# A change to a kernel

A Trainium2 kernel in raw Bass. Each change is traced through the code before it is run; then its result is given, and at the end why.

## The inputs

From the reference program:

~~~python
kernel_name = 'mk_hybrid_d1_jaxref_r8_982b76'
~~~

The reference program's inputs, by name, type and shape:

~~~text
L0_attn_a_x: float32 [4, 512, 128]
L0_attn_a_Wq: float32 [128, 128]
L0_attn_a_bq: float32 [128]
L0_attn_a_Wk: float32 [128, 128]
L0_attn_a_bk: float32 [128]
L0_attn_a_Wv: float32 [128, 128]
L0_attn_a_bv: float32 [128]
L0_attn_a_Wo: float32 [128, 128]
L0_attn_a_bo: float32 [128]
L0_attn_b_norm_g: float32 [128]
L0_attn_b_norm_b: float32 [128]
L0_attn_b_Wconcept: float32 [128, 128]
L0_attn_b_bconcept: float32 [128]
L0_attn_b_Wcg: float32 [128, 128]
L0_attn_b_bcg: float32 [128]
L0_attn_b_Wfg: float32 [64, 128]
L0_attn_b_bfg: float32 [64]
L0_attn_b_Wtg: float32 [1, 128]
L0_attn_b_btg: float32 [1]
L0_attn_b_Wband: float32 [4, 128]
L0_attn_b_bband: float32 [4]
L0_attn_b_Wsp: float32 [128, 128]
L0_attn_b_freq_importance: float32 [64]
L0_attn_b_log_decay: float32 [64]
L0_attn_b_frequencies: float32 [64]
L0_attn_b_dt: float32 [64]
L0_attn_b_Wgate: float32 [128, 128]
L0_attn_b_bgate: float32 [128]
L0_attn_b_Wfs: float32 [128, 128]
L0_attn_b_output_scale: float32 [1]
L0_attn_b_norm2_g: float32 [128]
L0_attn_b_norm2_b: float32 [128]
L0_attn_b_W1: float32 [512, 128]
L0_attn_b_b1: float32 [512]
L0_attn_b_W2: float32 [128, 512]
L0_attn_b_b2: float32 [128]
L0_ffn_W1: float32 [8, 512, 128]
L0_ffn_W2: float32 [8, 128, 512]
L0_ffn_Wr: float32 [8, 128]
~~~

## The kernel

This version passes the check below. Parts that the changes do not touch are left out, as marked.

~~~python
import math
from contextlib import ExitStack
import concourse.bass as bass
import numpy as np
from concourse import mybir
ALU = mybir.AluOpType
ACT = mybir.ActivationFunctionType
AX = mybir.AxisListType
F32 = mybir.dt.float32
BF16 = mybir.dt.bfloat16
I32 = mybir.dt.int32
U32 = mybir.dt.uint32
P = 128
B, S, D = 4, 512, 128
NT = B * S // P
TPB = S // P
EPS = 1e-5
ROUND = 12582912.0
NE, DFF = 8, 512
FT = DFF // P
NSLOT = (2 * NT * P + NE * (P - 1)) // P
GT = TPB
NG = NT // GT
# ... lines 24 to 26 left out
FIRST = (0, full_tiles(NG - 2), full_tiles(NG - 1), NSLOT)
STAGES = len(STAGE_GROUPS)
REGION = B * S + P
MW_PIECES = 4
ROW = D + 1
class Carver:
    def __init__(self, whole):
        self.whole, self.at = whole, 0
    def take(self, n):
        self.at += n
        return self.whole[:, self.at - n:self.at]
    def make(self, shape, dt=F32):
        a = self.take(math.prod(shape[1:])).bitcast(dt)
        if len(shape) == 3:
            return a.rearrange("p (a b) -> p a b", a=shape[1])
        if len(shape) == 4:
            return a.rearrange("p (a b c) -> p a b c", a=shape[1], b=shape[2])
        return a
class Chain:
    def __init__(self, engine, semaphore, base=0):
        self.engine, self.semaphore, self.count, self.base = engine, semaphore, 0, base
    def did(self, instruction):
        instruction.then_inc(self.semaphore, 1)
        self.count += 1
        return instruction
    def settle(self):
        self.engine.wait_ge(self.semaphore, self.base + self.count)
    def link(self, instruction):
        self.did(instruction)
        self.settle()
# ... lines 57 to 61 left out
    def sem(name):
        made.append(nc.alloc_semaphore(f"{tag}_{name}"))
        return made[-1]
# ... lines 65 to 74 left out
def over_slot_tiles(engine, step, steps=NSLOT + 3, begin=0):
# ... lines 76 to 80 left out
    for i in range(LOOPED, steps):
        step(i, i % 4)
class Router:
    def __init__(self, nc, ctx, c, mw, pads, xs_dram, s_weights):
        def sb(name, shape, dt=F32):
            return ctx.enter_context(nc.sbuf_tensor(f"r_{name}", shape, dt))
        self.c, self.mw, self.pad_rows, self.xs_dram, self.s_weights = c, mw, pads, xs_dram, s_weights
        self.stats = sb("stats", [P, NT, 6])
# ... lines 89 to 94 stand in the diff
        self.rest = sb("rest", [P, NT, NE])
        self.work = sb("work", [P, NT, NE])
        self.first = sb("first", [P, NT])
        self.oh = sb("oh", [P, 2, NT, NE])
        self.top = sb("top", [P, 2, NT])
        self.chosen = sb("chosen", [P, NT, NE], BF16)
        self.before = sb("before", [P, NT + 1, NE], BF16)
# ... lines 102 to 105 left out
        self.tiles = sb("tiles", [1, NE])
# ... lines 107 to 121 left out
    def begin(self, sem, x, bank_t, bank_r, bank_n):
        self.x, self.bank_t = x, bank_t
        self.logit_sums = lambda g: bank_r(g)[:, 0:GT * NE]
        self.rank_sums = lambda g: bank_r(g)[:, GT * NE:2 * GT * NE]
# ... lines 126 to 132 stand in the diff
        self.s_t = sem("router_T_psum")
        self.s_tc = sem("router_T_copied")
        self.s_lg = sem("logits")
        self.s_ch = sem("chosen")
        self.s_rank = sem("ranks")
        self.s_total = sem("totals")
# ... lines 139 to 141 left out
        self.s_slot = sem("slots")
        self.s_off = sem("expert_offsets")
# ... lines 144 to 146 left out
        self.chain = None
    def start(self, dve):
        self.chain = Chain(dve, self.s_chain)
# ... lines 150 to 195 stand in the diff
    def slots(self, dve, g):
        ch, ts = self.chain, slice(g * GT, (g + 1) * GT)
        dve.wait_ge(self.s_rank, g + 1)
        ch.link(dve.tensor_tensor(self.pos[:, ts, :], self.rank_sums(g).rearrange("p (t e) -> p t e", e=NE),
                                  bc(self.c["region"][:, :], GT, 1), ALU.add))
        for k in range(2):
            ch.did(dve.tensor_tensor(self.mine[:, ts, k, :], self.oh[:, k, ts, :], self.pos[:, ts, :], ALU.mult))
        ch.settle()
        ch.link(dve.tensor_reduce(self.slot[:, ts, :], self.mine[:, ts, :, :], AX.X, ALU.add))
        dve.tensor_copy(self.sloti[:, ts, :], self.slot[:, ts, :]).then_inc(self.s_slot, 1)
    def plan(self, dve, s):
        ch, c, tiles, taken = self.chain, self.c, self.tiles, self.taken
        at, last = slice(FIRST[s], FIRST[s + 1]), s == STAGES - 1
# ... lines 209 to 227 left out
        dve.tensor_scalar(self.eoff[:, at], eid, float(NE - 1), float(DFF), ALU.min, ALU.mult).then_inc(self.s_off, 1)
        ch.link(dve.tensor_reduce(first_tile, passed_tiles, AX.X, ALU.add))
        ch.link(dve.scalar_tensor_tensor(first_tile, place, taken[:, 0:1], first_tile, ALU.add, ALU.subtract))
        dve.wait_ge(self.s_off, 2 * s + 1)
        ch.link(dve.tensor_scalar(eid, eid, float(REGION), None, ALU.mult))
        dve.scalar_tensor_tensor(self.roff[:, at], first_tile, float(P), eid, ALU.mult, ALU.add).then_inc(self.s_off, 1)
# ... lines 234 to 238 left out
    def gates(self, dve):
        ch, gap, gate = self.chain, self.gap, self.gate
        dve.tensor_tensor(gap[:, :], self.top[:, 1, :], self.top[:, 0, :], ALU.subtract).then_inc(self.s_gap, 1)
        dve.wait_ge(self.s_egap, 1)
        ch.link(dve.tensor_scalar(gap[:, :], self.egap[:, :], 1.0, None, ALU.add))
        ch.link(dve.reciprocal(gate[:, 0, :], gap[:, :]))
# ... lines 245 to 253 stand in the diff
    def copy_T(self, act, g):
        act.wait_ge(self.s_t, g + 1)
        if g:
            act.wait_ge(self.s_lg, g)
        act.activation(self.xnT[:, :], self.bank_t(g), ACT.Copy).then_inc(self.s_tc, 1)
    def copy_rows(self, act, g):
        act.wait_ge(self.s_xn, (g + 1) * GT)
        act.activation(self.rows[:, 1, g * GT:(g + 1) * GT, 0:D], self.rows[:, 0, g * GT:(g + 1) * GT, 0:D],
                       ACT.Copy).then_inc(self.s_copy, 1)
    def gap_exponentials(self, act):
        act.wait_ge(self.s_gap, 1)
        act.activation(self.egap[:, :], self.gap[:, :], ACT.Exp).then_inc(self.s_egap, 1)
    def transposes(self, pe, g):
        pe.wait_ge(self.s_xn, GT * g + GT)
        if g:
            pe.wait_ge(self.s_tc, g)
        for t in range(GT):
            mm = pe.transpose(self.bank_t(g)[:, t * P:(t + 1) * P], self.rows[:, 0, GT * g + t, 0:D],
                              self.c["ident"][:, :])
        mm.then_inc(self.s_t, 1)
    def logits(self, pe, g):
        pe.wait_ge(self.s_weights, 16)
        pe.wait_ge(self.s_tc, g + 1)
        if g:
            pe.wait_ge(self.s_slot, g)
        for t in range(GT):
            mm = pe.matmul(self.logit_sums(g)[:, t * NE:(t + 1) * NE], self.xnT[:, t * P:(t + 1) * P],
                           self.mw["wr"][:, :], start=True, stop=True)
        mm.then_inc(self.s_lg, 1)
    def ranks(self, pe, g):
# ... lines 284 to 289 left out
    def totals(self, pe, s):
# ... lines 291 to 312 left out
    def scatter(self, pool, g, k, tiles=range(GT)):
# ... lines 314 to 322 left out
class Experts:
# ... lines 324 to 326 left out
        self.ps, self.x, self.c, self.mw, self.router = ps, x, c, mw, router
# ... lines 328 to 446 left out
    def scale_first(self, act):
        for t in range(NT):
            act.wait_ge(self.s_res[0][t // GT], 16)
            act.activation(self.ytok[:, 0, t, :], self.ytok[:, 0, t, :], ACT.Copy,
                           scale=self.router.gate[:, 0, t:t + 1]).then_inc(self.s_gated, 1)
# ... lines 452 to 470 left out
        sem = phase_semaphores(nc, ctx, "moe1")
# ... lines 472 to 496 left out
NH, DH = 16, 8
HG = 4
UNITS = B * NH // HG
GROUPS = NH // HG
# ... lines 501 to 506 left out
def attention(nc, ps, x, x_rows, c, consts, att, parts_dram, router, turns, experts, store, load_moe_weights, load_ssm_weights):
    with ExitStack() as ctx:
        def sb(name, shape, dt=F32):
            return ctx.enter_context(nc.sbuf_tensor(f"at_{name}", shape, dt))
        sem = phase_semaphores(nc, ctx, "at")
        w = {k: sb(f"w_{k}", list(v.shape)) for k, v in att.items()}
        hats = sb("hats", [P, 2, SLOTS, HG, S], BF16)
        hatq, hatk = hats[:, 0, :, :, :], hats[:, 1, :, :, :]
        vall = sb("vall", [P, NT, D])
        pt = store[:, 0:20 * S].rearrange("p (a k n) -> p a k n", a=2, k=5)
        vext = sb("vext", [P, TPB, NH, 32])
# ... lines 518 to 531 stand in the diff
        xnT = carve(2 * S).rearrange("p (a t) -> p a t", a=2)
        rot = carve(4 * S).rearrange("p (k m t) -> p k m t", k=2, m=2)
        full = carve(4 * S).rearrange("p (a k t) -> p a k t", a=2, k=2)
        rest = carve(2 * S).rearrange("p (k t) -> p k t", k=2)
        part = carve(6 * S).bitcast(BF16).rearrange("p (a k i t) -> p a k i t", a=2, k=2, i=3)
# ... lines 537 to 541 left out
        s_mv, s_std, s_xn, s_t, s_xc = sem("moments"), sem("std"), sem("xn"), sem("xnT_psum"), sem("xnT_copied")
        s_pr, s_rot, s_v = sem("projected"), sem("rotated"), sem("values")
        s_full, s_p0, s_r1, s_p1, s_p2 = (sem(f"split{k}") for k in range(5))
        s_store = [sem(f"parts_stored{b}") for b in range(B)]
        s_hat = [sem(f"hat{i}") for i in range(SLOTS)]
        s_a, s_ar, s_b, s_e = sem("a_psum"), sem("a_max"), sem("b_psum"), sem("b_exp")
# ... lines 548 to 554 stand in the diff
        tail_bank = lambda b, r: ps[:, 4 + r % 2, :] if b == B - 1 else bankM
        router_bank = lambda g: bankM if g < NG - 2 else bankA(1)
# ... lines 557 to 559 left out
        idle = Carver(router.rows[:, :, :, :].rearrange("p k t o -> p (k t o)"))
# ... lines 561 to 566 left out
        experts.begin(sem, {k: home.get(k, early).make(shape, dt) for k, (shape, dt) in Experts.SHAPES.items()}, staged=True)
        WQKV = ("wqk", "qk_bias", "wv", "rotary", "bv")
# ... lines 569 to 571 left out
        B_CHUNKS = [[(h, 0, 0, 0), (h, 1, 1, 0), (h, 3, 1, 384)] for h in range(4)] \
            + [[(h, 2, h // 2, 256 * (h % 2)) for h in range(4)]]
# ... lines 574 to 596 stand in the diff
                pe.wait_ge(s_xn, TPB * (b + 1))
                if b >= 2:
                    pe.wait_ge(s_xc, b - 1)
                for t in range(TPB):
                    mm = pe.transpose(ps[:, b % 2, t * P:(t + 1) * P], xn[:, b % 2, t, :], c["ident"][:, :])
                mm.then_inc(s_t, 1)
            def project(b):
# ... lines 604 to 609 left out
                if b >= 2:
                    pe.wait_ge(s_v, b - 1)
# ... lines 612 to 627 left out
            def b_chunk(u, k):
                n, slot = 5 * u + k, u % SLOTS
                if k == 0:
                    pe.wait_ge(s_md, 16 * (u + 1))
# ... lines 632 to 637 left out
            def pv(u, t):
                b, g = u // GROUPS, u % GROUPS
                pe.wait_ge(s_e, 5 * u + (4 if t < 2 else 5))
                pe.wait_ge(s_causal, 4 * u + t + 1)
                if t == 0:
                    if u:
                        pe.wait_ge(s_oc, u)
                    if g == 0:
                        pe.wait_ge(s_vx, b + 1)
# ... lines 647 to 651 left out
                if t == TPB - 1:
                    mm.then_inc(s_pv, 1)
            def max_rows(u):
                pe.wait_ge(s_mh, 2 * (u + 1))
                if u:
                    pe.wait_ge(s_mc, u)
                if u > GROUPS + 1 and tail_rounds_before(u):
# ... lines 659 to 669 stand in the diff
                                      mh[:, t, :, :].rearrange("p i h -> p (i h)"), c["ident_bf"][:, :])
                mm.then_inc(s_mt, 1)
            def tail(b, r):
# ... lines 673 to 680 stand in the diff
                    pe.wait_ge(s_tc, 6 * b + r - 1)
                if r == 5 and b == 0:
                    pe.wait_ge(s_wo, 32)
# ... lines 684 to 698 stand in the diff
            transposed(0)
            pe.wait_ge(s_wqkv, 16 * len(WQKV))
# ... lines 701 to 706 left out
            for u in range(2):
                for k in range(10):
                    a_chunk(u, k)
                    if (u, k) == (1, 1):
                        pe.wait_ge(s_v, B)
# ... lines 712 to 714 left out
            for u in range(UNITS):
                b, g = u // GROUPS, u % GROUPS
                for k in range(5):
                    if u + 2 < UNITS:
                        a_chunk(u + 2, 2 * k)
                    b_chunk(u, k)
                    if u + 2 < UNITS:
                        a_chunk(u + 2, 2 * k + 1)
                    if u and k:
                        pv(u - 1, k - 1)
# ... lines 725 to 743 stand in the diff
            expert(3)
            tail(B - 1, 4)
            expert(4)
            router.ranks(pe, 2)
            tail(B - 1, 5)
            expert(5)
            router.totals(pe, 1)
            expert(6)
            pe.wait_ge(router.s_off, 4)
# ... lines 753 to 762 left out
        def _(dve):
            ch = Chain(dve, s_chain)
            def moments(b):
                dve.wait_ge(s_x[b], 16)
                for t in range(b * TPB, (b + 1) * TPB):
                    ch.did(dve.bn_stats(stats[:, t, :], x[:, t, :]))
                ch.settle()
                for t in range(b * TPB, (b + 1) * TPB):
                    dve.bn_aggr(mv[:, t, :], stats[:, t, :]).then_inc(s_mv, 1)
            def normalize(b):
                ts = slice(b * TPB, (b + 1) * TPB)
                dve.wait_ge(s_std, b + 1)
                ch.link(dve.reciprocal(rstd[:, ts], std[:, ts]))
                if b >= 2:
                    dve.wait_ge(s_t, b - 1)
                for t in range(TPB):
                    n = b * TPB + t
                    dve.tensor_scalar(xn[:, b % 2, t, :], x[:, n, :], mv[:, n, 0:1], rstd[:, n:n + 1],
                                      ALU.subtract, ALU.mult).then_inc(s_xn, 1)
# ... lines 782 to 793 left out
            def rests(b):
                for k in range(2):
# ... lines 796 to 799 left out
                    dve.tensor_tensor(rest[:, k, :], full[:, b % 2, k, :], part[:, b % 2, k, 0, :],
                                      ALU.subtract).then_inc(s_r1, 1)
            def constants_bf():
# ... lines 803 to 805 left out
                dve.tensor_copy(c["before_bf"][:, :], c["before"][:, :]).then_inc(s_bf, 1)
# ... lines 807 to 823 left out
            def negate(u):
                dve.wait_ge(s_ar, 10 * (u + 1))
                if u:
                    dve.wait_ge(s_mt, u)
                dve.tensor_scalar(mh[:, :, 0, :], mx[:, u % 2, :, :], -1.0, None, ALU.mult).then_inc(s_mh, 1)
# ... lines 829 to 847 stand in the diff
                if r < 4:
# ... lines 849 to 854 stand in the diff
                                      bc(rden[:, :], DH, 2), ALU.mult).then_inc(s_tc, 1)
                elif r == 4:
                    dve.tensor_copy(onT[:, :], bank).then_inc(s_tc, 1)
                else:
# ... lines 859 to 871 stand in the diff
            moments(1)
            normalize(1)
# ... lines 874 to 876 left out
            moments(2)
# ... lines 878 to 891 left out
            router.start(dve)
            for u in range(2):
# ... lines 894 to 922 stand in the diff
            expert(2)
            tail(B - 1, 2)
            tail(B - 1, 3)
            router.first_choice(dve, 2)
            expert(3)
            router.second_choice(dve, 2)
            tail(B - 1, 4)
# ... lines 930 to 936 stand in the diff
            router.normalize(dve, 3)
            expert(7)
            router.first_choice(dve, 3)
            expert(8)
            router.second_choice(dve, 3)
# ... lines 942 to 950 left out
        def _(act):
            for k in WQKV:
                act.dma_start(w[k][tuple([slice(None)] * len(w[k].shape))], att[k]).then_inc(s_wqkv, 16)
            act.wait_ge(s_eps, 1)
            def deviations(b):
                act.wait_ge(s_mv, (b + 1) * TPB)
                act.activation(std[:, b * TPB:(b + 1) * TPB], mv[:, b * TPB:(b + 1) * TPB, 1], ACT.Sqrt,
                               bias=c["eps"][:, 0:1]).then_inc(s_std, 1)
            def copy_xnT(b):
# ... lines 960 to 962 left out
                act.activation(xnT[:, b % 2, :], ps[:, b % 2, :], ACT.Copy).then_inc(s_xc, 1)
            def first_parts(b):
                if b >= 2:
                    act.wait_ge(s_store[b - 2], 32)
                for k in range(2):
                    act.wait_ge(s_full, 2 * b + k + 1)
                    act.activation(part[:, b % 2, k, 0, :], full[:, b % 2, k, :], ACT.Copy).then_inc(s_p0, 1)
            def second_parts(b):
                for k in range(2):
                    act.wait_ge(s_r1, 2 * b + k + 1)
                    act.activation(part[:, b % 2, k, 1, :], rest[:, k, :], ACT.Copy).then_inc(s_p1, 1)
            def store(b):
                for k in range(2):
# ... lines 976 to 987 stand in the diff
            copy_xnT(1)
            first_parts(0)
# ... lines 990 to 1000 left out
                second_parts(b)
                store(b)
# ... lines 1003 to 1025 stand in the diff
            expert(3)
            expert(4)
            expert(5)
            router.deviation(act, 3)
            expert(6)
            router.copy_T(act, 3)
# ... lines 1032 to 1040 left out
        def _(pool):
# ... lines 1042 to 1048 left out
            def third_parts(b):
                if b >= 2:
                    pool.wait_ge(s_store[b - 2], 32)
                for k in range(2):
                    pool.wait_ge(s_p1, 2 * b + k + 1)
                    pool.wait_ge(s_r1, 2 * b + k + 1)
                    pool.tensor_tensor(part[:, b % 2, k, 2, :], rest[:, k, :], part[:, b % 2, k, 1, :],
                                       ALU.subtract).then_inc(s_p2, 1)
            pool.memset(c["one_rows"][:, :], 1.0).then_inc(s_one, 1)
            pool.memset(vext[:, :, :, :], 0.0).then_inc(s_fill, 1)
            pool.wait_ge(s_fill, 1)
            pool.memset(vext[:, :, :, DH:DH + 1], 1.0).then_inc(s_fill, 1)
# ... lines 1061 to 1064 left out
            pool.wait_ge(s_xn, NT)
            for b in range(B):
                xb = x[:, b * TPB:(b + 1) * TPB, :]
                pool.tensor_tensor(xb, xb, bc(w["bo"][:, :], TPB, 1), ALU.add).then_inc(s_bo, 1)
            pool.wait_ge(s_const, 16 * (len(consts) - 1))
            for u in range(UNITS):
                for t in range(TPB):
                    pool.wait_ge(s_e, 5 * u + (4 if t < 2 else 5))
                    chunk, col = PLACE[0, t]
                    if t == 2:
                        own = pt[:, u % 2, chunk, :].rearrange("p (h q) -> p h q", h=HG)[:, :, 0:P]
                    else:
# ... lines 1077 to 1082 stand in the diff
                    pool.wait_ge(turns.s_made, 1)
                    router.numbers(pool)
                if u in SCATTERS:
                    router.scatter(pool, *SCATTERS[u])
# ... lines 1087 to 1108 left out
        def _(sp):
            def load_x(b):
                ts = slice(b * TPB, (b + 1) * TPB)
                sp.dma_start(x[:, ts, :], x_rows[:, ts, :]).then_inc(s_x[b], 16)
            def load_hats(u):
                b, g, slot = u // GROUPS, u % GROUPS, u % SLOTS
                of = lambda k, p: parts_dram[b, k, p].rearrange("(d h) t -> d h t", h=NH)[:, HG * g:HG * (g + 1), :]
                for i in range(3):
                    rows = slice(3 * i * DH, 3 * (i + 1) * DH)
# ... lines 1118 to 1173 left out
NF, NB = 64, 4
# ... lines 1175 to 1179 left out
NQ = 4
# ... lines 1181 to 1185 left out
class Moments:
    def __init__(self, sb, sem, tag):
        self.stats = sb(f"{tag}_stats", [P, NT, 6])
        self.mv = sb(f"{tag}_mv", [P, NT, 2])
        self.std = sb(f"{tag}_std", [P, NT])
        self.rstd = sb(f"{tag}_rstd", [P, NT])
        self.s_st, self.s_mv, self.s_std = sem(f"{tag}_stats"), sem(f"{tag}_moments"), sem(f"{tag}_std")
        self.s_rstd, self.s_done = sem(f"{tag}_rstd"), sem(f"{tag}_normalized")
    def moments(self, dve, src, g):
        for t in range(g * TPB, (g + 1) * TPB):
            dve.bn_stats(self.stats[:, t, :], src[:, t, :]).then_inc(self.s_st, 1)
        dve.wait_ge(self.s_st, (g + 1) * TPB)
        for t in range(g * TPB, (g + 1) * TPB):
            dve.bn_aggr(self.mv[:, t, :], self.stats[:, t, :]).then_inc(self.s_mv, 1)
    def root(self, act, eps, g):
        ts = slice(g * TPB, (g + 1) * TPB)
        act.wait_ge(self.s_mv, (g + 1) * TPB)
        act.activation(self.std[:, ts], self.mv[:, ts, 1], ACT.Sqrt, bias=eps[:, 0:1]).then_inc(self.s_std, 1)
    def normalize(self, dve, dst, src, g):
        ts = slice(g * TPB, (g + 1) * TPB)
        dve.wait_ge(self.s_std, g + 1)
        dve.reciprocal(self.rstd[:, ts], self.std[:, ts]).then_inc(self.s_rstd, 1)
        dve.wait_ge(self.s_rstd, g + 1)
        for t in range(g * TPB, (g + 1) * TPB):
            dve.tensor_scalar(dst[:, t, :], src[:, t, :], self.mv[:, t, 0:1], self.rstd[:, t:t + 1],
                              ALU.subtract, ALU.mult).then_inc(self.s_done, 1)
class Turns:
    EARLY = ("dt_row", "freq_row", "steps", "bias_rows", "fi_row", "fi_col", "log_decay")
    def __init__(self, nc, ctx, c, dram):
        def sb(name, shape, dt=F32):
            return ctx.enter_context(nc.sbuf_tensor(f"tu_{name}", shape, dt))
# ... lines 1217 to 1222 left out
        self.bias = sb("bias", [3, TOK], BF16)
# ... lines 1224 to 1235 left out
    def angles(self, pool, part, temp, rows3):
        if part == 0:
            self.on_pool = Chain(pool, self.s_chain)
        ch = self.on_pool
# ... lines 1240 to 1244 left out
        def halves(a, hi, lo):
# ... lines 1246 to 1266 left out
        elif part == 2:
            step = bc(self.w["steps"][:, :], NF, 2)
# ... lines 1269 to 1281 left out
        else:
            full, head, rest = self.w["bias_rows"][:, :], rows3[0], rows3[1]
# ... lines 1284 to 1312 left out
        for k, (src, scale) in enumerate(((0, TWO_PI), (0, TWO_PI), (1, TWO_PI), (1, -TWO_PI))):
            act.activation(self.trig[:, :, k, :], self.turn[:, src, :, :], ACT.Sin, scale=scale).then_inc(self.s_a, 1)
def ssm(nc, ps, x, c, w, weights_loaded, tables_loaded, router, turns):
    with ExitStack() as ctx:
        def sb(name, shape, dt=F32):
            return ctx.enter_context(nc.sbuf_tensor(f"sm_{name}", shape, dt))
        sem = phase_semaphores(nc, ctx, "sm")
# ... lines 1320 to 1326 left out
        stats = sb("stats", [P, NT, 6])
        mv = sb("mv", [P, NT, 2])
        std = sb("std", [P, 2, NT])
        rstd = sb("rstd", [P, 2, NT])
# ... lines 1331 to 1346 left out
        part = cut(5120, 512)
# ... lines 1348 to 1357 left out
        s_ch, s_set = sem("dve_chain"), sem("small_constants")
        s_mv, s_std, s_rstd, s_xh = sem("moments"), sem("std"), sem("rstd"), sem("xh")
        s_t, s_xc = sem("xnT_psum"), sem("xnT_copied")
        s_ps, s_pv, s_pb = sem("gates_psum"), sem("values_psum"), sem("band_psum")
# ... lines 1362 to 1381 left out
        bankL, bankO = ps[:, 2, :], ps[:, 3, :]
        router.begin(sem, x, lambda g: ps[:, 0, :], lambda g: ps[:, 1, :], lambda s: ps[:, 2, :])
        tiles = lambda b: slice(b * TPB, (b + 1) * TPB)
# ... lines 1385 to 1388 left out
        def _(dve):
            ch = Chain(dve, s_ch)
            def moments(b):
                for t in range(b * TPB, (b + 1) * TPB):
                    ch.did(dve.bn_stats(stats[:, t, :], x[:, t, :]))
                ch.settle()
                for t in range(b * TPB, (b + 1) * TPB):
                    dve.bn_aggr(mv[:, t, :], stats[:, t, :]).then_inc(s_mv, 1)
            def normalize(b):
                dve.wait_ge(s_std, 2 * (b + 1))
                dve.reciprocal(rstd[:, :, tiles(b)], std[:, :, tiles(b)]).then_inc(s_rstd, 1)
                dve.wait_ge(s_rstd, b + 1)
                if b >= 2:
                    dve.wait_ge(s_t, b - 1)
                for t in range(TPB):
                    n = b * TPB + t
                    dve.tensor_scalar(xh[:, b % 2, t, :], x[:, n, :], mv[:, n, 0:1], rstd[:, 1, n:n + 1],
                                      ALU.subtract, ALU.mult).then_inc(s_xh, 1)
# ... lines 1407 to 1465 left out
            def multiply(q):
# ... lines 1467 to 1473 left out
                last = twice(kx) if q == NQ - 1 else kre
# ... lines 1475 to 1547 left out
            def add(b):
                dve.wait_ge(s_o, b + 1)
                dve.wait_ge(s_xs, b + 1)
                xb = x[:, tiles(b), :]
# ... lines 1552 to 1588 left out
        def _(pool):
# ... lines 1590 to 1607 left out
            def bias_x(b):
                pool.wait_ge(s_xh, TPB * (b + 1))
                xb = x[:, tiles(b), :]
# ... lines 1611 to 1635 left out
            for b in range(B):
                xb = x[:, tiles(b), :]
# ... lines 1638 to 1644 left out
        def _(act):
# ... lines 1646 to 1649 left out
                act.activation(std[:, 0, tiles(b)], var, ACT.Sqrt, bias=c["eps"][:, 0:1]).then_inc(s_std, 1)
                act.activation(std[:, 1, tiles(b)], var, ACT.Sqrt, bias=eps2[:, 0:1], scale=1.0 + EPS).then_inc(s_std, 1)
            def affine(b):
# ... lines 1653 to 1655 left out
                act.activation(xnT[:, b % 2, :], bankT, ACT.Identity, bias=w["norm_gb"][:, 1:2],
                               scale=w["norm_gb"][:, 0:1]).then_inc(s_xc, 1)
# ... lines 1658 to 1695 left out
            def gelu(b):
                for f in range(FT):
# ... lines 1698 to 1700 left out
                    act.activation(hid[:, b % 2, f, :], bankH(f), ACT.Gelu,
                                   bias=w["b1"][:, f:f + 1]).then_inc(s_hg, 1)
# ... lines 1703 to 1720 left out
        def _(pe):
# ... lines 1722 to 1816 left out
            def spectral_out(b):
# ... lines 1818 to 1822 left out
                for t in range(TPB):
                    to = bankP(b)[:, t * P:(t + 1) * P]
# ... lines 1825 to 1909 left out
def constants():
    f = np.float32
    k = np.arange(P)
    rows = lambda a: np.ascontiguousarray(np.broadcast_to(np.asarray(a, f).reshape(1, -1), (P, np.size(a))))
# ... lines 1914 to 1923 left out
    rows = np.zeros((2 * NE * P, ROW), np.float32)
# ... lines 1925 to 1979 left out
    rows = lambda a: np.ascontiguousarray(np.broadcast_to(a.reshape(1, -1), (P, a.size)))
# ... lines 1981 to 1983 left out
    bias = np.concatenate([g("bfg"), g("btg"), g("bcg"), g("bgate"), g("bconcept")])
# ... lines 1985 to 2009 left out
    rows = lambda a: np.ascontiguousarray(np.broadcast_to(a[None, :], (P, P)))
# ... lines 2011 to 2029 left out
def whole(nc, x_dram, out_dram, pads, consts, att, ssm_w, moe_w):
    whole_of = lambda t: t[tuple([slice(None)] * len(t.shape))]
    with ExitStack() as ctx:
        ps = ctx.enter_context(nc.psum_tensor("ps", [P, 8, S], F32))
# ... lines 2034 to 2043 left out
        router = Router(nc, ctx, c, mw, pads, xs, s_wr)
# ... lines 2045 to 2091 left out
~~~

## The check

Each version is built for the chip and then run in the instruction-level simulator with its race detector on. The run must end, and the outputs must be finite and agree with the reference within bounds. A version can fail by a data race, a semaphore race, a deadlock, NaN or inf, wrong values, a read of memory that it has not written, or a refusal by the build. The simulator fills memory that was never written with NaN and refuses most reads of bytes that still belong to an earlier tile.

## Change 1, to the kernel above

~~~diff
--- before.py
+++ after.py
@@ -89,6 +89,7 @@
         self.mv = sb("mv", [P, NT, 2])
         self.std = sb("std", [P, NT])
         self.rstd = sb("rstd", [P, NT])
+        self.step = sb("step", [P, NT])
         self.rows = sb("rows", [P, 2, NT, ROW])
         self.xnT = sb("xnT", [P, GT * P])
         self.lg = sb("lg", [P, NT, NE])
@@ -126,7 +127,7 @@
         self.total_sums = lambda s: bank_n(s)[:, 2 * GT * NE:2 * GT * NE + NE]
         self.s_chain = sem("router_chain")
         self.s_mv = sem("router_moments")
-        self.s_std = sem("router_std")
+        self.s_ln, self.s_std = sem("router_ln"), sem("router_std")
         self.s_number = sem("row_numbers")
         self.s_xn = sem("router_rows")
         self.s_copy = sem("second_rows")
@@ -150,46 +151,70 @@
         self.chain.did(dve.memset(self.taken[:, :], 0.0))
         self.chain.did(dve.memset(self.reached[:, 0:1], 0.0))
         self.chain.link(dve.memset(self.before[:, 0, :], 0.0))
-    def moments(self, dve, g):
+    def moments(self, dve, g, tiles=range(GT)):
         ch = self.chain
-        for t in range(g * GT, (g + 1) * GT):
-            ch.did(dve.bn_stats(self.stats[:, t, :], self.x[:, t, :]))
+        for t in tiles:
+            n = g * GT + t
+            ch.did(dve.bn_stats(self.stats[:, n, :], self.x[:, n, :]))
         ch.settle()
-        for t in range(g * GT, (g + 1) * GT):
-            dve.bn_aggr(self.mv[:, t, :], self.stats[:, t, :]).then_inc(self.s_mv, 1)
+        for t in tiles:
+            n = g * GT + t
+            dve.bn_aggr(self.mv[:, n, :], self.stats[:, n, :]).then_inc(self.s_mv, 1)
+    def refine(self, dve, g):
+        ch, ts = self.chain, slice(g * GT, (g + 1) * GT)
+        seed, work, rstd = self.std[:, ts], self.step[:, ts], self.rstd[:, ts]
+        dve.wait_ge(self.s_std, g + 1)
+        ch.link(dve.tensor_tensor(work, seed, seed, ALU.mult))
+        ch.link(dve.scalar_tensor_tensor(work, self.mv[:, ts, 1], EPS, work, ALU.add, ALU.mult))
+        ch.link(dve.tensor_scalar(work, work, -0.5, 1.5, ALU.mult, ALU.add))
+        ch.link(dve.tensor_tensor(rstd, seed, work, ALU.mult))
+    def rescale(self, dve, g, tiles=range(GT)):
+        for t in tiles:
+            n = g * GT + t
+            dve.tensor_scalar(self.rows[:, 0, n, 0:D], self.x[:, n, :], self.mv[:, n, 0:1], self.rstd[:, n:n + 1],
+                              ALU.subtract, ALU.mult).then_inc(self.s_xn, 1)
     def normalize(self, dve, g):
-        ts = slice(g * GT, (g + 1) * GT)
-        dve.wait_ge(self.s_std, g + 1)
-        self.chain.link(dve.reciprocal(self.rstd[:, ts], self.std[:, ts]))
-        for t in range(g * GT, (g + 1) * GT):
-            dve.tensor_scalar(self.rows[:, 0, t, 0:D], self.x[:, t, :], self.mv[:, t, 0:1], self.rstd[:, t:t + 1],
-                              ALU.subtract, ALU.mult).then_inc(self.s_xn, 1)
-    def first_max(self, dve, g, src, k):
+        self.refine(dve, g)
+        self.rescale(dve, g)
+    def highest(self, dve, g, src, k):
         ch, ts = self.chain, slice(g * GT, (g + 1) * GT)
-        work, top, first = self.work[:, ts, :], self.top[:, k, ts], self.first[:, ts]
+        work, top = self.work[:, ts, :], self.top[:, k, ts]
         ch.link(dve.tensor_reduce(top, src[:, ts, :], AX.X, ALU.max))
         ch.link(dve.tensor_tensor(work, src[:, ts, :], bc(top, NE, 2), ALU.is_equal))
         ch.link(dve.tensor_tensor(work, work, bc(self.c["falling"][:, :], GT, 1), ALU.mult))
+    def first_of(self, dve, g, k):
+        ch, ts = self.chain, slice(g * GT, (g + 1) * GT)
+        work, first = self.work[:, ts, :], self.first[:, ts]
         ch.link(dve.tensor_reduce(first, work, AX.X, ALU.max))
         ch.link(dve.tensor_tensor(self.oh[:, k, ts, :], work, bc(first, NE, 2), ALU.is_equal))
+    def choice(self, dve, g, part):
+        ch, ts = self.chain, slice(g * GT, (g + 1) * GT)
+        if part == 0:
+            if g:
+                dve.wait_ge(self.s_ch, g)
+            dve.wait_ge(self.s_lg, g + 1)
+            ch.link(dve.tensor_copy(self.lg[:, ts, :], self.logit_sums(g).rearrange("p (t e) -> p t e", e=NE)))
+            self.highest(dve, g, self.lg, 0)
+        elif part == 1:
+            self.first_of(dve, g, 0)
+            ch.link(dve.scalar_tensor_tensor(self.rest[:, ts, :], self.oh[:, 0, ts, :], -3e38, self.lg[:, ts, :],
+                                             ALU.mult, ALU.add))
+        elif part == 2:
+            self.highest(dve, g, self.rest, 1)
+            self.first_of(dve, g, 1)
+        else:
+            ch.link(dve.tensor_tensor(self.chosen[:, ts, :], self.oh[:, 0, ts, :], self.oh[:, 1, ts, :], ALU.add))
+            for t in range(g * GT, (g + 1) * GT):
+                m = dve.tensor_tensor(self.before[:, t + 1, :], self.before[:, t, :], self.chosen[:, t, :], ALU.add)
+                if t + 1 < (g + 1) * GT:
+                    ch.link(m)
+            m.then_inc(self.s_ch, 1)
     def first_choice(self, dve, g):
-        ch, ts = self.chain, slice(g * GT, (g + 1) * GT)
-        if g:
-            dve.wait_ge(self.s_ch, g)
-        dve.wait_ge(self.s_lg, g + 1)
-        ch.link(dve.tensor_copy(self.lg[:, ts, :], self.logit_sums(g).rearrange("p (t e) -> p t e", e=NE)))
-        self.first_max(dve, g, self.lg, 0)
+        self.choice(dve, g, 0)
+        self.choice(dve, g, 1)
     def second_choice(self, dve, g):
-        ch, ts = self.chain, slice(g * GT, (g + 1) * GT)
-        ch.link(dve.scalar_tensor_tensor(self.rest[:, ts, :], self.oh[:, 0, ts, :], -3e38, self.lg[:, ts, :],
-                                         ALU.mult, ALU.add))
-        self.first_max(dve, g, self.rest, 1)
-        ch.link(dve.tensor_tensor(self.chosen[:, ts, :], self.oh[:, 0, ts, :], self.oh[:, 1, ts, :], ALU.add))
-        for t in range(g * GT, (g + 1) * GT):
-            m = dve.tensor_tensor(self.before[:, t + 1, :], self.before[:, t, :], self.chosen[:, t, :], ALU.add)
-            if t + 1 < (g + 1) * GT:
-                ch.link(m)
-        m.then_inc(self.s_ch, 1)
+        self.choice(dve, g, 2)
+        self.choice(dve, g, 3)
     def choose(self, dve, g):
         self.first_choice(dve, g)
         self.second_choice(dve, g)
@@ -245,9 +270,11 @@
         dve.tensor_tensor(gate[:, 1, :], gate[:, 0, :], self.egap[:, :], ALU.mult).then_inc(self.s_gate, 1)
         dve.wait_ge(self.s_gate, 1)
     def deviation(self, act, g):
+        ts = slice(g * GT, (g + 1) * GT)
         act.wait_ge(self.s_mv, (g + 1) * GT)
-        act.activation(self.std[:, g * GT:(g + 1) * GT], self.mv[:, g * GT:(g + 1) * GT, 1], ACT.Sqrt,
-                       bias=self.c["eps"][:, 0:1]).then_inc(self.s_std, 1)
+        act.activation(self.std[:, ts], self.mv[:, ts, 1], ACT.Ln, bias=self.c["eps"][:, 0:1]).then_inc(self.s_ln, 1)
+        act.wait_ge(self.s_ln, g + 1)
+        act.activation(self.std[:, ts], self.std[:, ts], ACT.Exp, scale=-0.5).then_inc(self.s_std, 1)
     def copies(self, act, g):
         self.copy_T(act, g)
         self.copy_rows(act, g)
@@ -518,14 +545,16 @@
         mx = sb("mx", [P, 2, TPB, HG])
         mh = sb("mh", [P, TPB, 2, HG], BF16)
         mT = sb("mT", [2 * HG, S], BF16)
-        oT = w["rotary"]
+        oT_more = sb("oT_more", [P, S])
+        oT = lambda u: oT_more if u % 5 == 4 else w["rotary"][:, u % 5, :]
         rden = sb("rden", [P, NH])
         on = sb("on", [P, TPB, D])
         onT = w["wqk"]
-        stats = sb("stats", [P, NT, 6])
-        mv = sb("mv", [P, NT, 2])
-        std = sb("std", [P, NT])
-        rstd = sb("rstd", [P, NT])
+        small = Carver(on[:, :, :].rearrange("p t d -> p (t d)"))
+        stats = small.make([P, NT, 6])
+        mv = small.make([P, NT, 2])
+        std = small.make([P, NT])
+        rstd = small.make([P, NT])
         free = Carver(store)
         carve = free.take
         xn = carve(2 * TPB * D).rearrange("p (a t d) -> p a t d", a=2, d=D)
@@ -548,7 +577,7 @@
         s_pv, s_oc, s_vx, s_fill = sem("pv"), sem("o_copied"), sem("values_placed"), sem("fill")
         s_mh, s_mt, s_mc, s_md = sem("max_negated"), sem("maxT_psum"), sem("maxT_copied"), sem("max_rows")
         s_tt, s_tc, s_rd = sem("tail_psum"), sem("tail_read"), sem("denominator")
-        s_causal, s_bo = sem("causal"), sem("bo_added")
+        s_causal, s_bo, s_add = sem("causal"), sem("bo_added"), sem("attention_added")
         bankA = lambda k: ps[:, k % 2, :]
         chunkB = lambda k: ps[:, 2 + 2 * (k % 2):4 + 2 * (k % 2), :]
         bankO, bankM = ps[:, 6, :], ps[:, 7, :]
@@ -574,23 +603,25 @@
         PLACE = {(h, k): (n, S * bank + col) for n, ch in enumerate(B_CHUNKS) for h, k, bank, col in ch}
         def tail_rounds_before(u):
             b, g = (u - 1) // GROUPS, (u - 1) % GROUPS
-            return max(0, 6 * (b - 1) + (0, 0, 4, 6)[g])
-        TAIL = {(1, 1): 0, (1, 2): 1, (1, 3): 2, (1, 4): 3, (2, 1): 4, (2, 2): 5}
+            return max(0, 6 * (b - 1) + (0, 0, 3, 6)[g])
+        TAIL = {(1, 2): 0, (1, 3): 1, (1, 4): 2, (2, 0): 3, (2, 1): 4, (2, 2): 5}
         unit = lambda g, k, q: (GROUPS * (q + 1) + g, k)
-        early_groups = range(NG - 2)
-        ROUTE_DVE = {}
-        ROUTE_PE, ROUTE_ACT = {}, {}
-        for q in early_groups:
-            ROUTE_DVE |= {unit(2, 2, q): [("moments", q)], unit(2, 4, q): [("normalize", q)],
-                          unit(3, 3, q): [("first_choice", q)], unit(3, 4, q): [("second_choice", q)],
-                          unit(4, 2, q): [("slots", q)]}
-            ROUTE_PE |= {unit(3, 1, q): [("transposes", q)], unit(3, 2, q): [("logits", q)], unit(4, 1, q): [("ranks", q)]}
-            ROUTE_ACT |= {unit(2, 3, q): [("deviation", q)], unit(3, 1, q): [("copies", q)]}
-        v = UNITS - GROUPS
-        ROUTE_PE[v, 3] = [("totals", 0)]
-        ROUTE_DVE[v, 4] = [("plan", 0)]
-        ROUTE_DVE[v + 2, 2] = [("moments", NG - 2)]
-        SCATTERS = {unit(4, 4, 0)[0]: (0, 0), unit(4, 4, 0)[0] + 1: (0, 1), unit(4, 4, 1)[0]: (1, 0), unit(4, 4, 1)[0] + 1: (1, 1)}
+        ROUTE_DVE, ROUTE_PE, ROUTE_ACT, SCATTERS = {}, {}, {}, {}
+        halves = (range(0, 2), range(2, 4))
+        for q in range(B - 1):
+            ROUTE_DVE |= {unit(2, 4, q): [("moments", q, halves[0])], unit(3, 0, q): [("moments", q, halves[1])],
+                          unit(3, 1, q): [("refine", q)], unit(3, 2, q): [("rescale", q, halves[0])],
+                          unit(3, 3, q): [("rescale", q, halves[1])]}
+            ROUTE_PE |= {unit(3, 3, q): [("transposes", q)]}
+            ROUTE_ACT |= {unit(3, 0, q): [("deviation", q)], unit(3, 4, q): [("copies", q)]}
+        for q in range(NG - 2):
+            ROUTE_DVE |= {unit(4, 2, q): [("choice", q, 0)], unit(4, 3, q): [("choice", q, 1)],
+                          unit(4, 4, q): [("choice", q, 2)], unit(5, 0, q): [("choice", q, 3)], unit(5, 1, q): [("slots", q)]}
+            ROUTE_PE |= {unit(4, 1, q): [("logits", q)], unit(5, 1, q): [("ranks", q)]}
+            SCATTERS |= {unit(5, 0, q)[0]: (q, 0), unit(6, 0, q)[0]: (q, 1)}
+        ROUTE_ACT[unit(3, 4, NG - 2)] = [("copy_T", NG - 2)]
+        ROUTE_PE[UNITS - 2, 3] = [("totals", 0)]
+        ROUTE_DVE[UNITS - 2, 3] = [("plan", 0)]
         @block.tensor
         def _(pe):
             def transposed(b):
@@ -659,11 +690,11 @@
                     pe.wait_ge(s_tc, tail_rounds_before(u))
                 b, g = (u - 1) // GROUPS, (u - 1) % GROUPS
                 if b >= 2 and g == 0:
+                    pe.wait_ge(router.s_tc, b - 1)
+                if b >= 2 and g == 1:
                     pe.wait_ge(router.s_ch, b - 1)
-                if b >= 2 and g == 1:
+                if b >= 2 and g == 2:
                     pe.wait_ge(router.s_slot, b - 1)
-                    if b == B - 1:
-                        pe.wait_ge(router.s_off, 2)
                 out = bankM.bitcast(BF16)
                 for t in range(TPB):
                     mm = pe.transpose(out[0:2 * HG, t * P:(t + 1) * P],
@@ -673,8 +704,8 @@
                 last, dst = b == B - 1, tail_bank(b, r)
                 if r == 0:
                     pe.wait_ge(s_oc, GROUPS * (b + 1))
-                if r in (0, 4) and not last:
-                    pe.wait_ge(s_mc, min(GROUPS * (b + 1) + 3 + r // 4, UNITS))
+                if r in (0, 3) and not last:
+                    pe.wait_ge(s_mc, min(GROUPS * (b + 1) + 3 + r // 3, UNITS))
                 if (b or r) and (not last or r >= 4):
                     pe.wait_ge(s_tc, 6 * b + r)
                 elif r >= 2:
@@ -684,15 +715,18 @@
                 for t in range(TPB):
                     to = dst[:, t * P:(t + 1) * P]
                     if r < 4:
-                        mm = pe.transpose(to, oT[:, t, r * P:(r + 1) * P], c["ident"][:, :])
+                        mm = pe.transpose(to, oT(GROUPS * b + t)[:, r * P:(r + 1) * P], c["ident"][:, :])
                     elif r == 4:
                         mm = pe.transpose(to, on[:, t, :], c["ident"][:, :])
                     else:
                         mm = pe.matmul(to, onT[:, t * P:(t + 1) * P], w["wo"][:, :], start=True, stop=True)
                 mm.then_inc(s_tt, 1)
-            def route(what, group, u):
-                if what in ("transposes", "ranks"):
+            def route(u, what, group):
+                if group < NG - 2 and what in ("transposes", "logits", "ranks"):
                     pe.wait_ge(s_mc, min(u + 2, UNITS))
+                if what == "totals":
+                    pe.wait_ge(s_mc, UNITS)
+                    pe.wait_ge(s_tc, 6 * (B - 1))
                 {"transposes": router.transposes, "logits": router.logits, "ranks": router.ranks,
                  "totals": router.totals}[what](pe, group)
             pe.wait_ge(s_ident, 16)
@@ -725,19 +759,20 @@
                     if k == 0 and u + 1 < UNITS:
                         max_rows(u + 1)
                     if b and (g, k) in TAIL:
+                        if (g, k) == (1, 2) and b >= 2:
+                            pe.wait_ge(router.s_slot, b - 1)
                         tail(b - 1, TAIL[g, k])
-                    for what, group in ROUTE_PE.get((u, k), ()):
-                        route(what, group, u)
+                    for what in ROUTE_PE.get((u, k), ()):
+                        route(u, *what)
             def expert(i):
                 experts.tensor(pe, i, i % 4)
             expert(0)
             for t in range(TPB):
                 pv(UNITS - 1, t)
-            router.transposes(pe, 2)
+            router.logits(pe, 2)
             expert(1)
             tail(B - 1, 0)
             tail(B - 1, 1)
-            router.logits(pe, 2)
             expert(2)
             tail(B - 1, 2)
             tail(B - 1, 3)
@@ -829,19 +864,6 @@
                 dve.wait_ge(s_mh, 2 * u + 1)
                 dve.scalar_tensor_tensor(mh[:, :, 1, :], mx[:, u % 2, :, :], -1.0, mh[:, :, 0, :],
                                          ALU.mult, ALU.subtract).then_inc(s_mh, 1)
-            def rows_copy(u):
-                dve.wait_ge(s_mt, u + 1)
-                if u:
-                    dve.wait_ge(s_md, 16 * u)
-                dve.tensor_copy(mT[:, :], bankM.bitcast(BF16)[0:2 * HG, 0:S]).then_inc(s_mc, 1)
-            def place_values(b):
-                if b:
-                    dve.wait_ge(s_pv, GROUPS * b)
-                else:
-                    dve.wait_ge(s_fill, 2)
-                    dve.wait_ge(s_v, B)
-                src = vall[:, b * TPB:(b + 1) * TPB, :].rearrange("p t (h d) -> p (t h) d", d=DH)
-                dve.tensor_copy(vext[:, :, :, 0:DH].rearrange("p t h d -> p (t h) d"), src).then_inc(s_vx, 1)
             def tail(b, r):
                 bank = tail_bank(b, r)
                 dve.wait_ge(s_tt, 6 * b + r + 1)
@@ -849,6 +871,8 @@
                     o = bank.rearrange("p (h c) -> p h c", c=32)
                     if b or r:
                         dve.wait_ge(s_tc, 6 * b + r)
+                    if r == 0 and b:
+                        dve.wait_ge(s_add, b)
                     dve.reciprocal(rden[:, :], o[:, :, DH]).then_inc(s_rd, 1)
                     dve.wait_ge(s_rd, 4 * b + r + 1)
                     dve.tensor_tensor(on[:, r, :].rearrange("p (h d) -> p h d", d=DH), o[:, :, 0:DH],
@@ -859,13 +883,13 @@
                     dve.wait_ge(s_bo, b + 1)
                     xb = x[:, b * TPB:(b + 1) * TPB, :]
                     dve.tensor_tensor(xb, bank.rearrange("p (t d) -> p t d", d=D), xb, ALU.add).then_inc(s_tc, 1)
-            def route(what, group):
+            def route(what, group, *which):
                 if what == "moments":
-                    dve.wait_ge(s_tc, 6 * (group + 1))
-                if (what, group) == ("normalize", 0):
+                    dve.wait_ge(s_add, group + 1)
+                if (what, group) == ("rescale", 0):
                     dve.wait_ge(turns.s_made, 1)
-                {"moments": router.moments, "normalize": router.normalize, "first_choice": router.first_choice,
-                 "second_choice": router.second_choice, "slots": router.slots, "plan": router.plan}[what](dve, group)
+                {"moments": router.moments, "refine": router.refine, "rescale": router.rescale, "choice": router.choice,
+                 "slots": router.slots, "plan": router.plan}[what](dve, group, *which)
             dve.memset(c["eps"][:, :], EPS).then_inc(s_eps, 1)
             moments(0)
             normalize(0)
@@ -894,29 +918,21 @@
                 for k in range(10):
                     a_max(u, k)
                 negate(u)
-                if u == 0:
-                    rows_copy(u)
-            place_values(0)
             for u in range(UNITS):
                 b, g = u // GROUPS, u % GROUPS
                 for k in range(5):
                     if u + 2 < UNITS:
                         a_max(u + 2, 2 * k)
                         a_max(u + 2, 2 * k + 1)
-                    if k == 0 and u + 1 < UNITS:
-                        rows_copy(u + 1)
-                    if g == 0 and b and k == 3:
-                        place_values(b)
-                    if b and (g, k) in TAIL:
+                    if b and TAIL.get((g, k), 4) < 4:
                         tail(b - 1, TAIL[g, k])
-                    for what, group in ROUTE_DVE.get((u, k), ()):
-                        route(what, group)
+                    for what in ROUTE_DVE.get((u, k), ()):
+                        route(*what)
                 if u + 2 < UNITS:
                     negate(u + 2)
             def expert(i):
                 experts.vector(dve, i, i % 4)
             expert(0)
-            router.normalize(dve, 2)
             expert(1)
             tail(B - 1, 0)
             tail(B - 1, 1)
@@ -930,7 +946,8 @@
             expert(4)
             router.slots(dve, 2)
             tail(B - 1, 5)
-            route("moments", 3)
+            dve.wait_ge(s_tc, 6 * B)
+            router.moments(dve, 3)
             expert(5)
             router.plan(dve, 1)
             expert(6)
@@ -976,12 +993,31 @@
                     act.wait_ge(s_p2, 2 * b + k + 1)
                     act.dma_start(parts_dram[b, k].rearrange("i p t -> p i t"),
                                   part[:, b % 2, k, :, :]).then_inc(s_store[b], 16)
+            def rows_copy(u):
+                act.wait_ge(s_mt, u + 1)
+                if u:
+                    act.wait_ge(s_md, 16 * u)
+                act.activation(mT[:, :], bankM.bitcast(BF16)[0:2 * HG, 0:S], ACT.Copy).then_inc(s_mc, 1)
+            def place_values(b):
+                if b:
+                    act.wait_ge(s_pv, GROUPS * b)
+                else:
+                    act.wait_ge(s_fill, 2)
+                    act.wait_ge(s_v, B)
+                src = vall[:, b * TPB:(b + 1) * TPB, :].rearrange("p t (h d) -> p (t h) d", d=DH)
+                act.activation(vext[:, :, :, 0:DH].rearrange("p t h d -> p (t h) d"), src, ACT.Copy).then_inc(s_vx, 1)
+            def tail(b, r):
+                act.wait_ge(s_tt, 6 * b + r + 1)
+                if r == 4:
+                    act.activation(onT[:, :], tail_bank(b, r), ACT.Copy).then_inc(s_tc, 1)
+                else:
+                    act.activation(on[:, :, :].rearrange("p t d -> p (t d)"), tail_bank(b, r), ACT.Copy).then_inc(s_tc, 1)
             def o_copy(u):
                 b, g = u // GROUPS, u % GROUPS
                 act.wait_ge(s_pv, u + 1)
-                if g == 0 and b:
-                    act.wait_ge(s_tt, 6 * (b - 1) + 4)
-                act.activation(oT[:, g, :], bankO, ACT.Copy).then_inc(s_oc, 1)
+                if u >= 5:
+                    act.wait_ge(s_tt, 6 * ((u - 5) // GROUPS) + 4)
+                act.activation(oT(u)[:, :], bankO, ACT.Copy).then_inc(s_oc, 1)
             deviations(0)
             copy_xnT(0)
             deviations(1)
@@ -1003,23 +1039,30 @@
             turns.dt_gate(act)
             for b in (2, 3):
                 act.wait_ge(s_store[b], 32)
+            rows_copy(0)
+            place_values(0)
             for u in range(UNITS):
+                b, g = u // GROUPS, u % GROUPS
                 for k in range(5):
                     n = 5 * u + k
                     act.wait_ge(s_b, n + 1)
                     if k == 0 and u >= 2:
                         act.wait_ge(s_pv, u - 1)
                     act.activation(pt[:, u % 2, k, :], chunkB(n).rearrange("p a b -> p (a b)"), ACT.Exp).then_inc(s_e, 1)
+                    if k == 0 and u + 1 < UNITS:
+                        rows_copy(u + 1)
                     if k == 4 and u:
                         o_copy(u - 1)
+                        if b and g == 0:
+                            place_values(b)
+                    if b and TAIL.get((g, k), 0) >= 4:
+                        tail(b - 1, TAIL[g, k])
                     for part_, group in ROUTE_ACT.get((u, k), ()):
-                        (router.deviation if part_ == "deviation" else router.copies)(act, group)
+                        {"deviation": router.deviation, "copies": router.copies, "copy_T": router.copy_T}[part_](act, group)
             def expert(i):
                 experts.scalar(act, i, i % 4)
-            router.deviation(act, 2)
             expert(0)
             o_copy(UNITS - 1)
-            router.copy_T(act, 2)
             expert(1)
             expert(2)
             router.copy_rows(act, 2)
@@ -1077,6 +1120,11 @@
                         own = pt[:, u % 2, 0:HG, col:col + P]
                     pool.affine_select(out=own, in_=own, compare_op=ALU.is_ge, fill=0.0, base=0,
                                        pattern=[[0, HG], [1, P]], channel_multiplier=-1).then_inc(s_causal, 1)
+                if u // GROUPS and u % GROUPS == 1:
+                    b = u // GROUPS - 1
+                    xb = x[:, b * TPB:(b + 1) * TPB, :]
+                    pool.wait_ge(s_tc, 6 * (b + 1))
+                    pool.tensor_tensor(xb, xb, on[:, :, :], ALU.add).then_inc(s_add, 1)
                 if u < turns.PARTS:
                     turns.angles(pool, u, angle_temp, bias_temp)
                 if u == turns.PARTS:
~~~

### Trace

Step 1. Hunks in order.
- Router gains `step` [P, NT] and semaphore `s_ln`. `moments` takes tile lists, `normalize` splits into `refine` and `rescale`, and the choices split into `choice` parts 0 to 3.
- `deviation` becomes Ln then Exp(-0.5 x).
- `oT` becomes five slots: four in `w["rotary"]`, one in `oT_more`. stats, mv, std and rstd move into `on`.
- New `s_add`; the tail and route tables are rescheduled.
- PE: waits in `max_rows`, `tail` and `route`; transposes(2) moves into the loop.
- DVE loses `rows_copy`, `place_values` and tail rounds 4 and 5 except for the last batch. ACT gains them.
- Pool adds `on` to x.

Step 2. Router arithmetic. Ln(var+eps), `act.wait_ge(self.s_ln, g + 1)`, then Exp with scale -0.5 gives a seed s of rstd. `refine` forms s*s, then (var+EPS)*s*s, then 1.5-0.5w, then s*w: one Newton step for the reciprocal root. Every line is a `ch.link`, so each same-engine read is waited. In-place operands have equal shapes. `step` is written before it is read.

Step 3. `choice`. Part 0 copies logits and fills `work`; part 1 makes `oh` 0 and `rest`; part 2 repeats on `rest`; part 3 makes `chosen` and `before`. Other DVE work falls between the parts. Does any of it write `work`? The printed `a_max`, `negate` and tail users name other tensors. Part 0 of the next group waits `s_ch`, which covers the last unchained add.

Step 4. Table keys. `unit(g,k,q)` = (4(q+1)+g, k). DVE for q=0: moments (6,4) and (7,0), refine (7,1), rescale (7,2) and (7,3), choice (8,2) to (9,0), slots (9,1). q=1 adds 4; q=2 has only moments (14,4) and (15,0) to rescale (15,3). Does `|=` drop a key? The residues of u mod 4 differ between the two loops, and (14,3) for plan is free. ACT (15,4) is overwritten on purpose with `copy_T`, and `copy_rows(act, 2)` remains after the loop. Scatters are at 9, 10, 13, 14.

Step 5. Moved statistics. `on` has 512 floats per partition and the four carves take 96+32+16+16=160. The first real write of `on` is DVE tail(0,0) at u=5. The last statistics reads are `normalize(3)` on DVE, and ACT's reads precede `s_std`. The intervening semaphore chain through PE (`s_tt` 1) orders these reads before the write.

Step 6. oT slots. `o_copy(5)` writes slot 0, last held by unit 0; it waits `s_tt` >= 4, all four transposing rounds of batch 0. Round 3 is at PE (6,0), and ACT reaches `o_copy(5)` at (6,4), so there is no cycle. `o_copy(8)` waits 4, `o_copy(9)` waits 10 (PE (10,0)), `o_copy(13)` 16 (PE (14,0)), `o_copy(15)` 16. The last tail reads units 12 to 15 in slots 2, 3, 4, 0. No live slot is overwritten.

Step 7. Bank 7, first trip. PE tail(0,0) at (5,2) waits `s_mc` >= 7: max_rows(6) is at PE (5,0), rows_copy(6) at ACT (5,0). max_rows(7) at (6,0) waits `s_tc` >= 3, rounds 0 to 2 at (5,2) to (5,4). Round 3 at (6,0) waits `s_mc` >= 8, rows_copy(7) at ACT (6,0). Rounds 4 and 5 at (6,1), (6,2) wait 4 and 5, and max_rows(8) at (7,0) waits 6. For batch 2: `s_mc` >= 15, max_rows(15) waits 15, round 3 waits 16. Each handoff between PE, DVE and ACT has its wait, so no bank × quadrant collision, which the Trainium skill's page on PSUM makes an error even for two readers, arises here.

Step 8. Bank 7, router. transposes(0) at (7,3) waits `s_mc` >= 9; copy_T(0) is at ACT (7,4); max_rows(9) at (8,0) waits `router.s_tc` 1. logits(0) at (8,1) waits `s_mc` 10; DVE reads at (8,2); max_rows(10) at (9,0) waits `s_ch` 1, made at DVE (9,0) after only a_max(11,0) and (11,1), whose chunks PE has already issued. ranks(0) at (9,1) waits `s_mc` 11; slots at DVE (9,1); tail(1,0) at (9,2) waits `s_slot` 1, max_rows(11) too. For q=1 the values are `s_mc` 13, 14, 15, `s_ch` 2, `s_slot` 2. The removed `s_off` wait: totals(0) now stands at (14,3), after max_rows(15), with `s_mc` 16 and `s_tc` 18, and the last tail uses banks 4 and 5. The bodies of `totals` and `plan` are partly left out.

Step 9. Group 2 uses bank 1. The last a_chunk is issued at u=13; transposes(2) at (15,3) waits `s_xn` 12, which DVE raises after its last a_max. copy_T(2) at (15,4) needs `s_lg` 2, given at (12,1). logits(2) waits `s_tc` 3 and `s_slot` 2. Could an expert use bank 1? Before the change, transposes and logits of group 2 already stayed there across expert(1) and later; expert(0)'s banks are not printed.

Step 10. ACT's new work. rows_copy(u+1) waits `s_mt` and `s_md` 16(u+1); b_chunk(u+1,0) needs it only later. place_values(b) at (4b,4) follows `s_pv` 4b, while pv(4b,0) at (4b+1,1) waits `s_vx` b+1. deviation(0) at ACT (7,0) waits `s_mv` 4 from DVE (6,4) and (7,0); those need `s_add` 1, from ACT (6,2) through Pool. No backward edge. rows_copy(0) precedes every Exp and depends on PE and DVE, as far as printed; the producer of `s_v` is left out. The bf16 PSUM read is a legal ScalarE read.

Step 11. Pool's add. At u=5 it waits `s_tc` 6, raised at ACT (6,2). PE up to there needs `s_causal` only for unit 5, issued before the add. At u=9 and 13 it waits 12 and 18 likewise. Is the RAW on x after the bias add open, since no `s_bo` wait stands here? The Pool page warns that consecutive instructions are no barrier between cores. Both adds use the same partitions, so the same core, and affine_selects in between were waited by PE (`s_causal`), whose results lead to `s_tc`. Completion of those implies each core finished its bias share first. That closes it.

Step 12. `on` reuse. ACT writes `on` in round 5 after PE's round 4 read (`s_tt`). DVE round 0 of the next batch waits `s_add` b; the last batch waits 3, and three adds exist. `onT` is rewritten after `s_tt` of the previous round 5. The mixed DVE and ACT increments of `s_tc` are serialised by PE's waits, and DVE waits 18 before tail(3,0)'s increment.

Step 13. Space and names. Growth is 2048+64-640 bytes, and the total cannot be formed. One semaphore `s_ln` per router phase and `s_add` are added; the total is unseen. `("rescale", 0)` still waits `turns.s_made` before touching rows.

Step 14. No fault was found. The riskiest new access is Pool's read of `on` and x, closed by `pool.wait_ge(s_tc, 6 * (b + 1))` and DVE's `s_add` waits. Remaining doubt lies in left-out lines (SP order, space). The forecast is a pass.

Verdict before the run: it passes the check (chance of passing: 84 in 100).

### Result

The version passed the check.

## Why change 1 passed

A near version failed with a data race:

~~~text
RaceCondition: Single-core race (core 0)
READ(x) without proper synchronization with prior op WRITE(x) which is DVE instruction #520, but this READ is only synchronized with DVE instructions through #518.
Prior Instruction I-4439 : DVE TensorTensor wait:S[at_bo_added]>=4 out=[dt.float32@x_set+1536:[[2048, 128], [1, 512]]] in=[dt.float32@ps_set+2560:[[4096, 128], [1, 512]], dt.float32@x_set+1536:[[2048, 128], [1, 512]]] op=AluOpType.add  update:S[at_tail_read]++1
Current Instruction I-4440 : DVE BNStats out=[dt.float32@r_stats_set+72:[[96, 128], [1, 6]]] in=[dt.float32@x_set+1536:[[2048, 128], [1, 128]]]  update:S[at_router_chain]++1
~~~

From that version to this one:

~~~diff
--- before.py
+++ after.py
@@ -947,4 +947,5 @@
             router.slots(dve, 2)
             tail(B - 1, 5)
+            dve.wait_ge(s_tc, 6 * B)
             router.moments(dve, 3)
             expert(5)
~~~

The easiest place to break was the last batch's residual. The old `route("moments", 3)` carried `dve.wait_ge(s_tc, 6 * (group + 1))`, that is 24. The new `route` waits `s_add`, which Pool raises only for batches 0 to 2 (u = 5, 9, 13). Batch 3 is still added to x by DVE itself, in round 5 of `tail(B - 1, 5)`, so the change calls `router.moments(dve, 3)` directly, after `dve.wait_ge(s_tc, 6 * B)`, again 24.

The near version differs by that line alone. Its message names the pair: the DVE TensorTensor writing x at +1536 (3 × 512, batch 3) with `update:S[at_tail_read]++1`, then the BNStats reading x at +1536 into `r_stats_set+72` (tile 12 × 6) with no wait. The rule comes from the message and from the Trainium skill's VectorE page: program order and the DRAIN do not make a same-engine read-after-write safe; a semaphore wait does.

For batches 0 to 2 the Pool add waits `pool.wait_ge(s_tc, 6 * (b + 1))`, and `moments` waits `s_add` at group + 1. Bank 7 handoffs are closed by the `s_mc`, `s_tc`, `s_ch` and `s_slot` waits.

The trace in hindsight. The forecast was right, but its reasons miss the tightest place: no step mentions `dve.wait_ge(s_tc, 6 * B)` or how `router.moments(dve, 3)` is ordered after the DVE add. Step 14 ranks Pool's read of `on` and x as riskiest instead. Steps 7, 8, 10 and 12 decided the rest; their counts hold on recount.

Step 3 is false in "The printed `a_max`": only calls of it are printed, its body is left out. Step 8 (`totals`, `plan`), step 9 (banks of `expert(0)`), step 10 (producer of `s_v`) and step 13 (space, semaphore total) rested on left-out lines. The pass settles these doubts for the build and the simulator, not for the chip.

To carry over. When a change moves a producer to another engine for most batches and swaps the consumer's wait to the new semaphore, check the batch whose producer stays behind: it needs its old wait, or another wait or an explicit drain that covers the producer, even when producer and consumer are both on VectorE.
